# Small GpSimd memsets interleaved with the per-column indirect gathers in both edge phases

A Trainium2 kernel in raw Bass, reviewed for correctness before it was run.

## The reference

~~~python
import numpy as np
import jax
import jax.numpy as jnp
def _softmax(x, axis=-1):
    return jax.nn.softmax(x, axis=axis)
def _gelu(x):
    return jax.nn.gelu(x, approximate=True)
def _silu(x):
    return jax.nn.silu(x)
def _sigmoid(x):
    return jax.nn.sigmoid(x)
def _layernorm(x, axis=-1, eps=1e-05):
    m = jnp.mean(x, axis=axis, keepdims=True)
    v = jnp.var(x, axis=axis, keepdims=True)
    return (x - m) / jnp.sqrt(v + eps)
def _scatter_add(tgt, idx, src, axis=0):
    return tgt.at[idx].add(src)
def _segment_sum(src, seg, n):
    return jax.ops.segment_sum(src, seg, n)
kernel_name = 'mk_gnn_resnorm_d2_gnn_r8_0d7f06'
def setup_inputs(seed: int=0):
    np.random.seed(seed)
    _w = jnp.asarray
    def _rec_inputs():
        import jax
        import jax.numpy as jnp
        _gk = jax.random.key(seed)
        x = -0.000202 + 1 * jax.random.normal(jax.random.fold_in(_gk, 1), (12500, 128), jnp.float32)
        _s = jax.random.randint(jax.random.fold_in(_gk, 2), (100000,), 0, 12500, jnp.int32)
        _d = jax.random.randint(jax.random.fold_in(_gk, 3), (100000,), 0, 12500, jnp.int32)
        _loop = jnp.arange(12500, dtype=jnp.int32)
        src = jnp.concatenate([_s, _d, _loop])
        dst = jnp.concatenate([_d, _s, _loop])
        _o = jnp.argsort(dst, stable=True)
        src = src[_o]
        dst = dst[_o]
        edge_attr_128 = -4.21973e-05 + 0.999841 * jax.random.normal(jax.random.fold_in(_gk, 11), (212500, 128), jnp.float32)
        return (x, src, dst, edge_attr_128)
    x, src, dst, edge_attr_128 = _rec_inputs()
    def _L0_gnn_setup():
        import jax, jax.numpy as jnp
        import numpy as np
        NUM_HEADS = 8
        BN_EPS = 1e-05
        ATTN_EPS = 1e-06
        key = jax.random.key(seed)
        N, E, D = (6250, 75000, 128)
        ks = jax.random.split(key, 7)
        s = 1.0 / np.sqrt(D).astype(np.float32)
        return {'x': jax.random.normal(ks[0], (N, D), jnp.float32), 'edge_attr': jax.random.normal(ks[1], (E, D), jnp.float32), 'WQ': jax.random.normal(ks[2], (D, D), jnp.float32) * s, 'WK': jax.random.normal(ks[3], (D, D), jnp.float32) * s, 'WV': jax.random.normal(ks[4], (D, D), jnp.float32) * s, 'WE': jax.random.normal(ks[5], (D, D), jnp.float32) * s, 'bn_gamma': jnp.ones((D,), jnp.float32), 'bn_beta': jnp.zeros((D,), jnp.float32), 'edge_index': jax.random.randint(ks[6], (2, E), 0, N, dtype=jnp.int32)}
    _L0_gnn_all = _L0_gnn_setup()
    _L0_gnn_in = {k: v for k, v in _L0_gnn_all.items() if k in ('WQ', 'WK', 'WV', 'WE', 'bn_gamma', 'bn_beta')}
    del _L0_gnn_all
    def _L1_gnn_setup():
        import jax, jax.numpy as jnp
        import numpy as np
        NEG_SLOPE = 0.2
        BN_EPS = 1e-05
        SM_EPS = 1e-16
        def _bn_relu(h, gamma, beta):
            mu = h.mean(axis=0)
            var = ((h - mu) ** 2).mean(axis=0)
            return jax.nn.relu((h - mu) * jax.lax.rsqrt(var + BN_EPS) * gamma + beta)
        N, E, C = (6250, 100000, 128)
        key = jax.random.key(seed)
        ks = jax.random.split(key, 12)
        s = 1.0 / np.sqrt(C)
        return {'x': jax.random.normal(ks[0], (N, C), jnp.float32), 'edge_index': jax.random.randint(ks[1], (2, E), 0, N, jnp.int64), 'W': jax.random.uniform(ks[2], (C, C), jnp.float32, -s, s), 'att_src': jax.random.uniform(ks[3], (C,), jnp.float32, -s, s), 'att_dst': jax.random.uniform(ks[4], (C,), jnp.float32, -s, s), 'bias_gat': jnp.zeros((C,), jnp.float32), 'W1': jax.random.uniform(ks[5], (C, C), jnp.float32, -s, s), 'b1': jax.random.uniform(ks[6], (C,), jnp.float32, -s, s), 'g1': jnp.ones((C,), jnp.float32), 'be1': jnp.zeros((C,), jnp.float32), 'W2': jax.random.uniform(ks[7], (C, C), jnp.float32, -s, s), 'b2': jax.random.uniform(ks[8], (C,), jnp.float32, -s, s), 'g2': jnp.ones((C,), jnp.float32), 'be2': jnp.zeros((C,), jnp.float32)}
    _L1_gnn_all = _L1_gnn_setup()
    _L1_gnn_in = {k: v for k, v in _L1_gnn_all.items() if k in ('W', 'att_src', 'att_dst', 'bias_gat', 'W1', 'b1', 'g1', 'be1', 'W2', 'b2', 'g2', 'be2')}
    del _L1_gnn_all
    return {'x': x, 'src': src, 'dst': dst, 'edge_attr_128': edge_attr_128, 'L0_gnn_WQ': _L0_gnn_in['WQ'], 'L0_gnn_WK': _L0_gnn_in['WK'], 'L0_gnn_WV': _L0_gnn_in['WV'], 'L0_gnn_WE': _L0_gnn_in['WE'], 'L0_gnn_bn_gamma': _L0_gnn_in['bn_gamma'], 'L0_gnn_bn_beta': _L0_gnn_in['bn_beta'], 'L1_gnn_W': _L1_gnn_in['W'], 'L1_gnn_att_src': _L1_gnn_in['att_src'], 'L1_gnn_att_dst': _L1_gnn_in['att_dst'], 'L1_gnn_bias_gat': _L1_gnn_in['bias_gat'], 'L1_gnn_W1': _L1_gnn_in['W1'], 'L1_gnn_b1': _L1_gnn_in['b1'], 'L1_gnn_g1': _L1_gnn_in['g1'], 'L1_gnn_be1': _L1_gnn_in['be1'], 'L1_gnn_W2': _L1_gnn_in['W2'], 'L1_gnn_b2': _L1_gnn_in['b2'], 'L1_gnn_g2': _L1_gnn_in['g2'], 'L1_gnn_be2': _L1_gnn_in['be2']}
def reference(x, src, dst, edge_attr_128, L0_gnn_WQ, L0_gnn_WK, L0_gnn_WV, L0_gnn_WE, L0_gnn_bn_gamma, L0_gnn_bn_beta, L1_gnn_W, L1_gnn_att_src, L1_gnn_att_dst, L1_gnn_bias_gat, L1_gnn_W1, L1_gnn_b1, L1_gnn_g1, L1_gnn_be1, L1_gnn_W2, L1_gnn_b2, L1_gnn_g2, L1_gnn_be2):
    import jax
    import jax.numpy as jnp
    def _L0_gnn_ref(x, edge_attr, WQ, WK, WV, WE, bn_gamma, bn_beta, edge_index):
        import jax, jax.numpy as jnp
        import numpy as np
        NUM_HEADS = 8
        BN_EPS = 1e-05
        ATTN_EPS = 1e-06
        N, D = x.shape
        H = NUM_HEADS
        dh = D // H
        Q = (x @ WQ).reshape(N, H, dh)
        K = (x @ WK).reshape(N, H, dh)
        V = (x @ WV).reshape(N, H, dh)
        Eh = (edge_attr @ WE).reshape(-1, H, dh)
        src, dst = (edge_index[0], edge_index[1])
        score = K[src] * Q[dst] / jnp.sqrt(jnp.float32(dh)) * Eh
        score = jnp.exp(jnp.clip(score.sum(-1, keepdims=True), -5.0, 5.0))
        msg = V[src] * score
        wV = jax.ops.segment_sum(msg, dst, num_segments=N)
        Z = jax.ops.segment_sum(score, dst, num_segments=N)
        h_attn = (wV / (Z + ATTN_EPS)).reshape(N, D)
        h = x + h_attn
        mean = h.mean(axis=0)
        var = jnp.mean((h - mean) ** 2, axis=0)
        return (h - mean) * jax.lax.rsqrt(var + BN_EPS) * bn_gamma + bn_beta
    def _L1_gnn_ref(x, edge_index, W, att_src, att_dst, bias_gat, W1, b1, g1, be1, W2, b2, g2, be2):
        import jax, jax.numpy as jnp
        import numpy as np
        NEG_SLOPE = 0.2
        BN_EPS = 1e-05
        SM_EPS = 1e-16
        def _bn_relu(h, gamma, beta):
            mu = h.mean(axis=0)
            var = ((h - mu) ** 2).mean(axis=0)
            return jax.nn.relu((h - mu) * jax.lax.rsqrt(var + BN_EPS) * gamma + beta)
        N = x.shape[0]
        loops = jnp.arange(N, dtype=edge_index.dtype)
        src = jnp.concatenate([edge_index[0], loops])
        dst = jnp.concatenate([edge_index[1], loops])
        xl = x @ W
        a_src = xl @ att_src
        a_dst = xl @ att_dst
        e = jax.nn.leaky_relu(a_src[src] + a_dst[dst], NEG_SLOPE)
        m = jax.ops.segment_max(e, dst, num_segments=N)
        e = jnp.exp(e - m[dst])
        denom = jax.ops.segment_sum(e, dst, num_segments=N)
        alpha = e / (denom[dst] + SM_EPS)
        out = jax.ops.segment_sum(alpha[:, None] * xl[src], dst, num_segments=N) + bias_gat
        h = _bn_relu(out @ W1 + b1, g1, be1)
        h = _bn_relu(h @ W2 + b2, g2, be2)
        return h + x
    edge_index = jnp.stack([src, dst])
    x = _layernorm(x + _L0_gnn_ref(x, edge_attr_128, L0_gnn_WQ, L0_gnn_WK, L0_gnn_WV, L0_gnn_WE, L0_gnn_bn_gamma, L0_gnn_bn_beta, edge_index), axis=-1)
    x = _layernorm(x + _L1_gnn_ref(x, edge_index, L1_gnn_W, L1_gnn_att_src, L1_gnn_att_dst, L1_gnn_bias_gat, L1_gnn_W1, L1_gnn_b1, L1_gnn_g1, L1_gnn_be1, L1_gnn_W2, L1_gnn_b2, L1_gnn_g2, L1_gnn_be2), axis=-1)
    return x
_drawn_inputs = setup_inputs
def setup_inputs(seed=0):
    import zlib
    import numpy as np
    out = dict(_drawn_inputs(seed))
    spreads = {'L0_gnn_bn_gamma': (1.0, 0.2),
     'L0_gnn_bn_beta': (0.0, 0.1),
     'L1_gnn_bias_gat': (0.0, 0.8),
     'L1_gnn_g1': (1.0, 0.2),
     'L1_gnn_be1': (0.0, 0.279),
     'L1_gnn_g2': (1.0, 0.2),
     'L1_gnn_be2': (0.0, 0.1)}
    factors = {'L1_gnn_b1': 8.0, 'L1_gnn_b2': 8.0}
    for name, (base, spread) in spreads.items():
        noise = np.random.default_rng([zlib.crc32(name.encode()), seed]).standard_normal(out[name].shape)
        drawn = base * np.exp(spread * noise) if base else spread * noise
        out[name] = jnp.asarray(drawn.astype(out[name].dtype))
    for name, factor in factors.items():
        out[name] = (out[name] * factor).astype(out[name].dtype)
    return out
~~~

## The kernel before

This version passed the check below.

Parts that the change does not touch are left out, as marked.

~~~python
from contextlib import ExitStack
import concourse.bass as bass
from concourse import mybir
F32 = mybir.dt.float32
I32 = mybir.dt.int32
ALU = mybir.AluOpType
ACT = mybir.ActivationFunctionType
AX = mybir.AxisListType.X
P = 128
D = 128
H = 8
DH = D // H
N = 12500
E = 212500
G = 512
NG = -(-N // G)
NP = NG * G
T = G // P
NB = NP // P
CE = 512
K = CE // P
U, V = 8, 16
B = 8
STAGES = 3
NC = -(-(-(-E // CE)) // V) * V
CR = 104
CJ = NC // CR
W = 64
SG = N // NG
ROW1 = 132
LAST = E - (NC - 1) * CE
FAR_ROW = 32
SHIFTS = N // W + 1
FAR = 1.0e6
MASKED = -1.0e30
NORM_EPS = 1e-5
PIECES = ((0, 3), (3, 12), (12, NG))
DEN_PIECES = ((0, 2), (2, 9), (9, 17), (17, NG))
XK_PIECES = ((0, 2), (2, 6), (6, 11), (11, 18), (18, NG))
LEAD = 2
DMA_LEAD = 16
ATTN_EPS = 1e-6
SM_EPS = 1e-16
ROW0 = 2 * D + H
SLOPE = 0.2
CLIP = 5.0
# ... lines 47 to 61 left out
def counted(nc, ctx, m, name):
    m["used"].append(ctx.enter_context(nc.semaphore(name)))
# ... lines 64 to 117 left out
def build(nc, xt, xk, src_cols, dst_rows, dst_cols, edges, weights, vectors, out):
    with ExitStack() as ctx:
        def sb(name, shape, dt=F32):
            return ctx.enter_context(nc.sbuf_tensor(name, shape, dt))
        def dram(name, shape, dt=F32):
            return nc.dram_tensor(name, shape, dt, kind="Internal").ap()
# ... lines 124 to 132 left out
        m["inv_row1"] = dram("inv_row1", [NP])
        m["local_table"] = dram("local_table", [NC, CE])
        m["base_table"] = dram("base_table", [NC], I32)
        m["far_table"] = dram("far_table", [NC], I32)
        m["acc"] = sb("acc", [P, 2, NP])
        m["dst_local"] = sb("dst_local", [P, NC, K])
        m["base_row"] = sb("base_row", [P, NC + 1], I32)
        m["w"] = sb("w", [P, 7, D])
        m["vec"] = sb("vec", [P, 11])
        m["ident"] = sb("ident", [P, P])
        m["iota"] = sb("iota", [P, W])
        m["shifts"] = sb("shifts", [P, SHIFTS])
        m["used"] = []
        m["passed"] = ctx.enter_context(nc.semaphore("passed"))
        m["rows_in"] = [ctx.enter_context(nc.semaphore(f"rows_in{i}")) for i in range(V)]
        m["power"] = sb("power", [P, T])
        edges0(nc, m, xk, src_cols, dst_rows, dst_cols, edges, weights, vectors)
        far_windows0(nc, m, src_cols, edges)
        m["third"] = sb("third", [P, NP])
        m["raw"] = sb("raw", [P, 4, K, W])
        m["pw"] = sb("pw", [P, 2, K, W])
        m["off"] = sb("off", [P, K, W])
        spare = m["pw"].rearrange("p b k w -> p (b k w)")
        m["rate"] = spare[:, 0:NB]
        m["both"] = spare[:, NB:3 * NB].rearrange("p (n a) -> p n a", a=2)
        m["self_logit"] = spare[:, 3 * NB:4 * NB]
        nodes0(nc, m, xt)
        edges1(nc, m, src_cols)
        far_windows1(nc, m, src_cols)
        nodes1(nc, m, out)
def edges0(nc, m, xk, src_cols, dst_rows, dst_cols, edges, weights, vectors):
    with ExitStack() as ctx:
        sem = lambda name: counted(nc, ctx, m, name)
        sb = lambda name, shape, dt=F32: ctx.enter_context(nc.sbuf_tensor(name, shape, dt))
        ps = lambda name, shape: ctx.enter_context(nc.psum_tensor(name, shape, F32))
        acc = m["acc"]
        weights_in, rows_in, cols_in = sem("weights_in"), sem("rows_in"), sem("cols_in")
        xk_in = [sem(f"xk_in{piece}") for piece in range(len(XK_PIECES))]
        base_ready, base_stored, base_back = sem("base_ready"), sem("base_stored"), sem("base_back")
        ident_zero, made, step, scratch_free = sem("ident_zero"), sem("made"), sem("pro_step"), sem("scratch_free")
        projected, taken = sem("projected"), sem("taken")
        kv_stored = [sem(f"kv_stored{s}") for s in range(STAGES)]
        q_stored = [sem(f"q_stored{s}") for s in range(2)]
        rows = acc[0:CR, 0, 0:CJ * CE].rearrange("p (j e) -> p j e", e=CE)
        low = acc[0:CR, 0, CJ * CE:2 * CJ * CE].rearrange("p (j e) -> p j e", e=CE)
        rows_i = acc[0:CR, 0, 2 * CJ * CE:3 * CJ * CE].bitcast(I32).rearrange("p (j e) -> p j e", e=CE)
        cols_i = acc[:, 0, 3 * CJ * CE:3 * CJ * CE + NC * K].bitcast(I32).rearrange("p (c k) -> p c k", k=K)
        nodes_x = acc[:, 1, :].rearrange("p (g k q) -> p g k q", k=T, q=P)
        base_f = sb("base_f", [P, CJ])
        base_i = sb("base_i", [P, CJ], I32)
        far_f = sb("far_f", [P, CJ])
        far_i = sb("far_i", [P, CJ], I32)
        base_all_i = sb("base_all_i", [P, NC], I32)
        base_all = sb("base_all", [P, NC])
        far_row = sb("far_row", [P, NC + 1])
        kv_out = sb("kv_out", [P, STAGES, T, 2 * D])
        q_out = sb("q_out", [P, 2, T, D])
        kv_rows = m["kv_table"].rearrange("(g p k) d -> g p (k d)", k=T, p=P)
        q_rows = m["q_table"].rearrange("(g p k) d -> g p (k d)", k=T, p=P)
        src_in = [sem(f"src_in{i}") for i in range(2)]
        edge_in = [sem(f"edge_in{u}") for u in range(4)]
        window_in = [sem(f"window_in{u}") for u in range(4)]
        kv_in = m["rows_in"][0:U]
        local_in = [sem(f"local_in{u}") for u in range(4)]
        local_ready, local_stored, line_made = sem("local_ready"), sem("local_stored"), sem("line_made")
        hot_ready, hott_ready = sem("hot_ready"), sem("hott_ready")
        sums_out, turned = sem("sums_out"), sem("spread_and_turned")
        gated, scored = sem("gated"), sem("scored")
        weighed, valued, summed, added = sem("weighed"), sem("valued"), sem("summed"), sem("added")
        mult, clear = sem("mult"), sem("cleared")
        idx = sb("idx", [P, 2, B * K], I32)
        eat = sb("eat", [P, 4, CE])
        qw = sb("qw", [W, 4, D])
        local = sb("local", [W, 4, CE])
        line = sb("line", [P, 1])
        kv = sb("kv_g", [P, U, K, ROW0])
        hot = sb("hot", [P, 4, K, W])
        hott = sb("hott", [W, 2, CE])
        prod = sb("prod", [P, CE])
        score = sb("score", [P, 2, K * H])
        sums = sb("sums", [W, 2, D + H])
        ps_pair = ps("ps_pair", [P, 2, 2, CE])
        ps_eh = ps_pair[:, 0].rearrange("p b (k d) -> p b k d", d=D)
        ps_q = ps_pair[:, 1].rearrange("p b (k d) -> p b k d", d=D)
        ps_sum = ps("ps_sum", [P, 2, CE // 2])
        ps_turn = ps("ps_turn", [P, 2, CE])
        ps_iota = ps("ps_iota", [P, CE])[:, 0:W]
        regs = ctx.enter_context(ExitStack())
        block = ctx.enter_context(nc.Block())
        @block.sync
        def _(sp):
            sp.dma_start(rows_i, dst_rows.rearrange("(p j) e -> p j e", j=CJ)).then_inc(rows_in, 16)
            sp.dma_start(cols_i, dst_cols).then_inc(cols_in, 16)
            def load_src(first, i):
                sp.dma_start(idx[:, i], src_cols[:, bass.ds(first, B * K)]).then_inc(src_in[i], 16)
            def load_edges(c, u):
                sp.dma_start(eat[:, u % 4], edges[bass.ds(c, 1)].rearrange("a d e -> d (a e)")).then_inc(edge_in[u % 4], 16)
            bases = base_registers(sp, regs, V, "sp0_base")
            def load_window(u, j):
                base = known_base(nc, sp, bases[j])
                sp.dma_start(qw[:, u % 4], m["q_table"][bass.ds(base, W), :]).then_inc(window_in[u % 4], 16)
            def load_local(c, u):
                sp.dma_start(local[:, u % 4], m["local_table"][bass.ds(c, 1), :].partition_broadcast(W)).then_inc(local_in[u % 4], 16)
            load_src(0, 0)
            load_src(B * K, 1)
            sp.wait_ge(base_ready, 1)
            sp.dma_start(m["base_table"].rearrange("(p j) -> p j", j=CJ), base_i[0:CR, :]).then_inc(base_stored, 16)
            sp.dma_start(m["far_table"].rearrange("(p j) -> p j", j=CJ), far_i[0:CR, :]).then_inc(base_stored, 16)
            def store_kv(g):
                sp.wait_ge(taken, 2 * g + 2)
                sp.dma_start(kv_rows[g], kv_out[:, g % STAGES].rearrange("p k d -> p (k d)")).then_inc(kv_stored[g % STAGES], 16)
            sp.wait_ge(local_ready, 1)
            sp.dma_start(m["local_table"].rearrange("(p j) e -> p j e", j=CJ), low).then_inc(local_stored, 16)
            for g in range(6):
                store_kv(g)
            sp.wait_ge(base_stored, 32)
            sp.dma_start(m["base_row"][0:1, 0:NC], m["base_table"].unsqueeze(0)).then_inc(base_back, 16)
            sp.dma_start(m["base_row"][FAR_ROW:FAR_ROW + 1, 0:NC], m["far_table"].unsqueeze(0)).then_inc(base_back, 16)
            sp.dma_start(base_all_i[:], m["base_table"].partition_broadcast(P)).then_inc(base_back, 16)
            for g in range(6, NG):
                store_kv(g)
            sp.wait_ge(local_stored, 16)
            for u in range(4):
                load_local(u, u)
                load_edges(u, u)
            for g in range(NG):
                sp.wait_ge(taken, 2 * NG + g + 1)
                sp.dma_start(q_rows[g], q_out[:, g % 2].rearrange("p k d -> p (k d)")).then_inc(q_stored[g % 2], 16)
            sp.wait_ge(base_back, 48)
            for s in range(2):
                sp.wait_ge(q_stored[s], 16 * ((NG + 1 - s) // 2))
            load_bases(sp, m, bases[0:4], 0)
            for u in range(4):
                load_window(u, u)
            def body(c, v, peeled):
                if v == 0:
                    load_bases(sp, m, bases[0:V - 4] if peeled else bases, c + 4)
                sp.wait_ge(turned, c + 1)
                if not (peeled and c + 4 >= NC):
                    load_local(c + 4, v)
                    load_edges(c + 4, v)
                    load_window(v, v)
                if v % B == 5 and not (peeled and c + 11 >= NC):
                    sp.wait_ge(kv_in[7], landed(c, v % U, 16 * K, U))
                    load_src((c - v) * K + (v // B + 2) * (B * K), v // B)
            over_chunks(sp, body, NC, V)
        @block.gpsimd
        def _(pool):
            nc.gpsimd.memset(m["ident"][:], 0.0).then_inc(ident_zero, 1)
            pool.wait_ge(ident_zero, 1)
            nc.gpsimd.affine_select(out=m["ident"][:], in_=m["ident"][:], compare_op=ALU.not_equal, fill=1.0,
                                    base=0, pattern=[[-1, P]], channel_multiplier=1).then_inc(made, 1)
            nc.gpsimd.iota(m["iota"][:], pattern=[[1, W]], base=0, channel_multiplier=0,
                           allow_small_or_imprecise_dtypes=True).then_inc(made, 1)
            nc.gpsimd.iota(m["shifts"][:], pattern=[[W, SHIFTS]], base=0, channel_multiplier=0,
                           allow_small_or_imprecise_dtypes=True).then_inc(made, 1)
            nc.gpsimd.memset(m["power"][:], -0.5).then_inc(made, 1)
            nc.gpsimd.iota(line[:], pattern=[[0, 1]], base=0, channel_multiplier=1,
                           allow_small_or_imprecise_dtypes=True).then_inc(made, 1)
            pool.wait_ge(scratch_free, 1)
            pool.wait_ge(local_stored, 16)
            nc.gpsimd.memset(acc[:, 0], 0.0).then_inc(clear, 1)
            def gather(c, v, last=False):
                u, i = v % U, v // B
                if u == 0:
                    pool.wait_ge(src_in[i], landed(c, v, 16, V))
                alone(pool, m["passed"])
                for k in range(-(-LAST // P) if last else K):
                    nc.gpsimd.indirect_dma_start(
                        out=kv[:, u, k, 0:2 * D], out_offset=None, in_=m["kv_table"],
                        in_offset=bass.IndirectOffsetOnAxis(ap=idx[:, i, u * K + k:u * K + k + 1],
                                                            axis=0)).then_inc(kv_in[u], 16)
            for s in range(STAGES):
                pool.wait_ge(kv_stored[s], 16 * (-(-(NG - s) // STAGES)))
            for u in range(U):
                gather(u, u)
            def body(c, v, peeled):
                pool.wait_ge(summed, c + 1 + LEAD)
                gather(c + U, (v + U) % V, peeled and c + U == NC - 1)
            over_chunks(pool, body, NC - U, V)
            pool.wait_ge(made, 5)
            pool.wait_ge(clear, 1)
        @block.tensor
        def _(pe):
            lead(pe, [summed], LEAD)
            wkv = m["w"][:, WK:WV + 1, :].rearrange("p a d -> p (a d)")
            pe.wait_ge(weights_in, 32)
            for g in range(NG):
                for piece, (first, end) in enumerate(XK_PIECES):
                    if g == first:
                        pe.wait_ge(xk_in[piece], 16)
                if g >= 2:
                    pe.wait_ge(taken, 2 * g - 2)
                for k in range(T):
                    mm = nc.tensor.matmul(ps_pair[:, g % 2, k // 2, at(k % 2, 2 * D)], nodes_x[:, g, k], wkv, start=True, stop=True)
                    if k % 2 == 1:
                        mm.then_inc(projected, 1)
            for g in range(NG):
                pe.wait_ge(taken, 2 * NG - 2 + g // 2 * 2 if g < 4 else 2 * NG + g - 3)
                for k in range(T):
                    mm = nc.tensor.matmul(ps_pair[:, 1 - g % 4 // 2, g % 2, at(k, D)], nodes_x[:, g, k], m["w"][:, WQ], start=True, stop=True)
                mm.then_inc(projected, 1)
            pe.wait_ge(made, 5)
            pe.wait_ge(taken, 3 * NG)
            def spread_out(c, u, first=False):
                b = u % 2
                pe.wait_ge(edge_in[u % 4], landed(c, u % 4, 16, 4))
                if not first:
                    pe.wait_ge(gated, c - 1 + LEAD)
                for k in range(K):
                    nc.tensor.matmul(ps_eh[:, b, k], eat[:, u % 4, at(k, P)], m["w"][:, WE], start=True, stop=True)
                pe.wait_ge(window_in[u % 4], landed(c, u % 4, 16, 4))
                pe.wait_ge(hott_ready, c + 1)
                for k in range(K):
                    mm = nc.tensor.matmul(ps_q[:, b, k], hott[:, b, at(k, P)], qw[:, u % 4], start=True, stop=True)
                if first:
                    mm.then_inc(turned, 1)
            def sum_up(c, u):
                b = u % 2
                pe.wait_ge(hot_ready, c + 1)
                pe.wait_ge(valued, c + 1)
                pe.wait_ge(sums_out, c - 1 + LEAD)
                for k in range(K):
                    mm = nc.tensor.matmul(ps_sum[0:W, b, 0:D + H], hot[:, u % 4, k], kv[:, u, k, D:ROW0],
                                          start=(k == 0), stop=(k == K - 1))
                mm.then_inc(summed, 1)
            def turn_sums(c, u):
                b = u % 2
                pe.wait_ge(sums_out, c + 1 + LEAD)
                pe.wait_ge(added, c - 1 + LEAD)
                nc.tensor.matmul(ps_turn[:, b, 0:W], sums[:, b, 0:D], m["ident"][0:W, 0:W], start=True, stop=True)
                nc.tensor.matmul(ps_turn[0:H, b, W:2 * W], sums[:, b, D:D + H], m["ident"][0:W, 0:W],
                                 start=True, stop=True).then_inc(turned, 1)
            spread_out(0, 0, True)
            spread_out(1, 1, True)
            def body(c, u, peeled):
                sum_up(c, u)
                if not (peeled and c + 2 >= NC):
                    spread_out(c + 2, (u + 2) % U)
                turn_sums(c, u)
            over_chunks(pe, body, NC, U)
        @block.scalar
        def _(act):
            act.dma_start(m["w"][:], weights).then_inc(weights_in, 16)
            for piece, (first, end) in enumerate(XK_PIECES):
                act.dma_start(acc[:, 1, first * G:end * G], xk[:, first * G:end * G]).then_inc(xk_in[piece], 16)
            act.dma_start(m["vec"][:], vectors).then_inc(weights_in, 16)
            lead(act, [sums_out], LEAD)
# ... lines 381 to 497 left out
def far_windows0(nc, m, src_cols, edges):
    with ExitStack() as ctx:
        sem = lambda name: counted(nc, ctx, m, name)
        sb = lambda name, shape, dt=F32: ctx.enter_context(nc.sbuf_tensor(name, shape, dt))
        ps = lambda name, shape: ctx.enter_context(nc.psum_tensor(name, shape, F32))
# ... lines 503 to 518 left out
        def _(sp):
# ... lines 520 to 525 left out
            over_far_windows(sp, m, body)
        @block.gpsimd
        def _(pool):
            def body(c, j, visit):
                pool.wait_ge(src_in, visit * 16)
                alone(pool, m["passed"])
                for k in range(K):
                    nc.gpsimd.indirect_dma_start(
                        out=kv[:, k], out_offset=None, in_=m["kv_table"],
                        in_offset=bass.IndirectOffsetOnAxis(ap=idx[:, k:k + 1], axis=0)).then_inc(kv_in, 16)
# ... lines 536 to 609 left out
def one_over_deviation(nc, out, var, power):
    return nc.gpsimd.tensor_tensor(out, var, power, ALU.pow)
def nodes0(nc, m, xt):
    with ExitStack() as ctx:
        done_with, m["used"] = m["used"], []
        sem = lambda name: counted(nc, ctx, m, name)
        sb = lambda name, shape, dt=F32: ctx.enter_context(nc.sbuf_tensor(name, shape, dt))
        ps = lambda name, shape: ctx.enter_context(nc.psum_tensor(name, shape, F32))
# ... lines 618 to 654 left out
        def _(sp):
# ... lines 656 to 665 left out
            for s in range(4):
                sp.wait_ge(row_out[s], 16 * ((NG + 3 - s) // 4))
        @block.gpsimd
        def _(pool):
            for piece, (first, end) in enumerate(PIECES):
                pool.wait_ge(xt_in[piece], 16)
                for g in range(first, end):
                    pool.wait_ge(divided, g + 1)
                    nc.gpsimd.tensor_tensor(acc[:, 0, at(g, G)], acc[:, 0, at(g, G)], third[:, at(g, G)],
                                            ALU.add).then_inc(h_ready, 1)
            pool.wait_ge(bn_var, 1)
            one_over_deviation(nc, dev[:], mv[:, 1:2], m["power"][:, 0:1]).then_inc(bn_dev, 1)
            def put_aside(g):
                pool.wait_ge(scaled, g + 1)
                nc.gpsimd.tensor_copy(both[:, at(g, T)], xl[:, g % 4, :, D:D + 2]).then_inc(aside, 1)
            for g in range(NG):
                pool.wait_ge(ln_var, g + 1)
# ... lines 683 to 764 left out
                nc.vector.tensor_tensor(part, part, ps_wide[:, g % 2], ALU.mult).then_inc(divided, 1)
            def slice_stats(g):
                dve.wait_ge(h_ready, g + 1)
                nc.vector.bn_stats(stats[:, g], acc[:, 0, at(g, SG)]).then_inc(counted_slices, 1)
            for piece in range(3):
                invert(piece)
            dve.wait_ge(wa_made, 1)
            nc.vector.tensor_copy(waug[:, D:D + 2], ps_small[:, 1, 0:2]).then_inc(wa_ready, 1)
            for g in range(NG):
                if g == 4:
                    invert(3)
                divide(g)
                if g >= 2:
                    slice_stats(g - 2)
            slice_stats(NG - 2)
            slice_stats(NG - 1)
            dve.wait_ge(counted_slices, NG)
            do(nc.vector.bn_aggr(mv[:], stats[:].rearrange("p g s -> p (g s)")))
            nc.vector.tensor_scalar(mv[:, 1:2], mv[:, 1:2], NORM_EPS, None, ALU.add).then_inc(bn_var, 1)
            dve.wait_ge(bn_dev, 1)
            nc.vector.tensor_tensor(scale[:], dev[:], vec[:, GAMMA0:GAMMA0 + 1], ALU.mult).then_inc(scale_ready, 1)
            dve.wait_ge(scale_ready, 1)
            def add_x(g):
                if g >= 4:
                    dve.wait_ge(centred, g - 3)
                nc.vector.scalar_tensor_tensor(y[:, g % 4], acc[:, 0, at(g, G)], scale[:], third[:, at(g, G)], ALU.mult,
                                               ALU.add).then_inc(y_ready, 1)
            def add_eps(g):
                dve.wait_ge(var_made, g + 1)
                if g >= 2:
                    dve.wait_ge(ln_dev, g - 1)
                nc.vector.tensor_scalar(lvar[:, g % 2], ps_small[:, g % 2, 0:T], NORM_EPS, None, ALU.add).then_inc(ln_var, 1)
            def scale_rows(g):
                dve.wait_ge(ln_dev, g + 1)
                dve.wait_ge(rows_made, g + 1)
                if g >= 4:
                    dve.wait_ge(row_out[g % 4], 16 * (g // 4))
                    dve.wait_ge(aside, g - 3)
                nc.vector.tensor_tensor(xl[:, g % 4], ps_xl[:, at(g % 2, T), 0:ROW1],
                                        rate[:, at(g, T)].unsqueeze(2).to_broadcast([P, T, ROW1]), ALU.mult).then_inc(scaled, 1)
            do(nc.vector.tensor_tensor(shift[:], mv[:, 0:1], scale[:], ALU.mult))
            nc.vector.tensor_tensor(shift[:], vec[:, BETA0:BETA0 + 1], shift[:], ALU.subtract).then_inc(shift_ready, 1)
            add_x(0)
            dve.wait_ge(ct_made, 1)
            nc.vector.tensor_copy(ct[:], ps_small[:, 0, 0:1]).then_inc(ct_ready, 1)
            add_x(1)
            add_x(2)
            for g in range(NG):
                add_eps(g)
                if exists(g + 3):
                    add_x(g + 3)
                if g >= 1:
                    scale_rows(g - 1)
            scale_rows(NG - 1)
def edges1(nc, m, src_cols):
    with ExitStack() as ctx:
        sem = lambda name: ctx.enter_context(nc.semaphore(name))
        sb = lambda name, shape, dt=F32: ctx.enter_context(nc.sbuf_tensor(name, shape, dt))
        ps = lambda name, shape: ctx.enter_context(nc.psum_tensor(name, shape, F32))
        src_in = [sem(f"src1_in{i}") for i in range(2)]
        ad_in = [sem(f"ad_in{u}") for u in range(U)]
        xl_in = m["rows_in"]
        past = [16 * K * (NC // U) - (16 * (K - 1) if u == U - 1 else 0) if u < U else 0 for u in range(V)]
        summed_logit, leaky, off_ready, masked = sem("summed_logit"), sem("leaky"), sem("off_ready"), sem("masked")
        largest, turned, column = sem("largest"), sem("max_turned_and_spread"), sem("max_column")
        max_step, shifted = sem("max_step"), sem("shifted")
        weighed, summed, rescaled, added, set_up = sem("weighed1"), sem("summed1"), sem("rescaled"), sem("added1"), sem("set_up")
        max_written, slots_summed = sem("max_written"), sem("slots_summed")
        ad_turned, ad_copied, ad_stored = sem("ad_turned"), sem("ad_copied"), sem("ad_stored")
        self_step, self_ready, self_spread, self_kept = sem("self_step"), sem("self_ready"), sem("self_spread"), sem("self_kept")
        rate_spread, x1_ready, row_turned, row_kept = sem("rate_spread"), sem("x1_ready"), sem("row_turned"), sem("row_kept")
        x1_stored = [sem(f"x1_stored{b}") for b in range(NG // 5)]
        ones_set = sem("ones_set1")
        idx = sb("idx1", [P, 2, B * K], I32)
        adw = sb("adw", [P, U, W])
        xg = sb("xg", [P, V, K, ROW1])
        ones = m["w"][:, WQ]
        raw, off, pw = m["raw"], m["off"], m["pw"]
        top = sb("top", [P, 2, W])
        col = sb("col", [W, 2])
        newm = sb("newm", [P, 2, W])
        drop = sb("drop", [P, 2, W])
        pws = sb("pws", [P, 2, W])
        ps_lg = ps("ps_lg", [P, 4, G])
        lg, fade = ps_lg[:, :, 0:K * W].rearrange("p b (k w) -> p b k w", w=W), ps_lg[:, :, K * W:(K + 1) * W]
        ps_tops = ps("ps_tops", [P, 2, G])
        ps_top, ps_max = ps_tops[:, :, 0:P], ps_tops[:, :, P:P + W]
        ps_sum = ps("ps_sum1", [P, 2, CE // 2])
        ps_iota = ps("ps_iota1", [P, G])[:, 0:W]
        regs = ctx.enter_context(ExitStack())
        block = ctx.enter_context(nc.Block())
        acc, third = m["acc"], m["third"]
        rate, both, self_logit = m["rate"], m["both"], m["self_logit"]
        x1t = acc[:, 1].rearrange("p (g n) -> p g n", n=G)
        ad = off.rearrange("p k w -> p (k w)")[0:NB, 0:P]
        @block.sync
        def _(sp):
            def load_src(first, i):
                sp.dma_start(idx[:, i], src_cols[:, bass.ds(first, B * K)]).then_inc(src_in[i], 16)
            bases = base_registers(sp, regs, U, "sp1_base")
            def load_window(u):
                base = known_base(nc, sp, bases[u])
                sp.dma_start(adw[:, u], m["ad_row"][bass.ds(base, W)].partition_broadcast(P)).then_inc(ad_in[u], 16)
            load_src(0, 0)
            load_src(B * K, 1)
            load_bases(sp, m, bases, 0)
            sp.wait_ge(ad_copied, 1)
            sp.dma_start(m["ad_row"].rearrange("(n p) -> n p", p=P), ad).then_inc(ad_stored, 16)
            sp.wait_ge(x1_ready, 1)
            sp.dma_start(m["x1t_table"][:, at(0, G)], x1t[:, 0]).then_inc(x1_stored[0], 16)
            sp.wait_ge(ad_stored, 16)
            for u in range(U):
                load_window(u)
            for g in range(1, NG):
                sp.wait_ge(x1_ready, g + 1)
                sp.dma_start(m["x1t_table"][:, at(g, G)], x1t[:, g]).then_inc(x1_stored[g // 5], 16)
            def body(c, u, peeled):
                if u % U == 0 and not (peeled and c + U >= NC):
                    load_bases(sp, m, bases, c + U)
                sp.wait_ge(largest, c + 1)
                if not (peeled and c + U >= NC):
                    load_window(u % U)
                if u % B == 0 and not (peeled and c + 2 * B >= NC):
                    sp.wait_ge(xl_in[u + B - 1], landed(c, u, 16 * K, V) + past[u + B - 1])
                    load_src((c - u) * K + (u // B + 2) * (B * K), u // B)
            over_chunks(sp, body, NC, V)
            for finished in m["used"]:
                sp.sem_clear(finished)
        @block.gpsimd
        def _(pool):
            def gather(c, u, last=False):
                if u % B == 0:
                    pool.wait_ge(src_in[u // B], landed(c, u, 16, V))
                alone(pool, m["passed"])
                for k in range(-(-LAST // P) if last else K):
                    nc.gpsimd.indirect_dma_start(
                        out=xg[:, u, k], out_offset=None, in_=m["xl_table"],
                        in_offset=bass.IndirectOffsetOnAxis(ap=idx[:, u // B, u % B * K + k:u % B * K + k + 1],
                                                            axis=0)).then_inc(xl_in[u], 16)
            for u in range(V):
                gather(u, u)
            def body(c, u, peeled):
                pool.wait_ge(summed, c + 1 + LEAD)
                gather(c + V, u, peeled and c + V == NC - 1)
            over_chunks(pool, body, NC - V, V)
        @block.tensor
        def _(pe):
            lead(pe, [summed], LEAD)
            nc.tensor.matmul(ps_tops[0:NB, 0, 0:P], both[:, :, 1], m["ident"][:], start=True, stop=True).then_inc(ad_turned, 1)
            def spread_rate(g):
                if g >= 2:
                    pe.wait_ge(x1_ready, g - 1)
                for k in range(T):
                    mm = nc.tensor.matmul(ps_lg[:, g % 2, at(k, P)], rate[:, g * T + k:g * T + k + 1].to_broadcast([P, P]),
                                          m["ident"][:], start=True, stop=True)
                mm.then_inc(rate_spread, 1)
            def spread_self(g):
                pe.wait_ge(self_ready, 1)
                if g >= 2:
                    pe.wait_ge(self_kept, g - 1)
                for k in range(T):
                    mm = nc.tensor.matmul(ps_lg[:, 2 + g % 2, at(k, P)],
                                          self_logit[:, g * T + k:g * T + k + 1].to_broadcast([P, P]),
                                          m["ident"][:], start=True, stop=True)
                mm.then_inc(self_spread, 1)
            def turn_row(g):
                pe.wait_ge(x1_ready, g + 1)
                if g == 0:
                    pe.wait_ge(ad_copied, 1)
                if g >= 2:
                    pe.wait_ge(row_kept, g - 1)
                nc.tensor.matmul(ps_tops[:, g % 2], m["w"][:, W1G], x1t[:, g], start=True, stop=True).then_inc(row_turned, 1)
            spread_rate(0)
            for g in range(NG):
                spread_self(g)
                if exists(g + 1):
                    spread_rate(g + 1)
                turn_row(g)
            pe.wait_ge(row_kept, NG)
            def turn_top(c, u):
                pe.wait_ge(largest, c + 1)
                nc.tensor.matmul(ps_top[0:W, u % 2, 0:P], top[:, u % 2], m["ident"][:], start=True, stop=True).then_inc(turned, 1)
            def spread_max(c, u):
                pe.wait_ge(column, c + 1)
                mm = nc.tensor.matmul(ps_max[:, u % 2, 0:W], col[:, u % 2:u % 2 + 1].to_broadcast([W, P]),
                                      m["ident"][0:W, 0:W], start=True, stop=True)
                if isinstance(c, int) and c == NC - 1:
                    mm.then_inc(turned, 1)
            def sum_up(c, u):
                b = u % 2
                pe.wait_ge(slots_summed, c + 1)
                for k in range(K):
                    nc.tensor.matmul(ps_sum[:, b, 0:W], xg[:, u, k, 0:D], pw[:, b, k], start=(k == 0), stop=(k == K - 1))
                nc.tensor.matmul(ps_sum[:, b, W:2 * W], ones, pws[:, b], start=True, stop=True).then_inc(summed, 1)
            for c in range(3):
                turn_top(c, c)
                spread_max(c, c)
            turn_top(3, 3)
            sum_up(0, 0)
            def body(c, u, peeled):
                if not (peeled and c + 3 >= NC):
                    spread_max(c + 3, (u + 3) % V)
                if not (peeled and c + 4 >= NC):
                    turn_top(c + 4, (u + 4) % V)
                if not (peeled and c + 1 >= NC):
                    sum_up(c + 1, (u + 1) % V)
            over_chunks(pe, body, NC, V)
        @block.scalar
        def _(act):
            lead(act, [weighed], LEAD)
            act.wait_ge(ad_turned, 1)
            nc.scalar.copy(ad, ps_tops[0:NB, 0, 0:P]).then_inc(ad_copied, 1)
            for g in range(NG):
                act.wait_ge(self_spread, g + 1)
                act.wait_ge(x1_ready, g + 1)
# ... lines 980 to 1125 left out
def far_windows1(nc, m, src_cols):
    with ExitStack() as ctx:
        sem = lambda name: ctx.enter_context(nc.semaphore(name))
        sb = lambda name, shape, dt=F32: ctx.enter_context(nc.sbuf_tensor(name, shape, dt))
        ps = lambda name, shape: ctx.enter_context(nc.psum_tensor(name, shape, F32))
# ... lines 1131 to 1147 left out
        def _(sp):
# ... lines 1149 to 1153 left out
            over_far_windows(sp, m, body)
        @block.gpsimd
        def _(pool):
            def body(c, j, visit):
                pool.wait_ge(src_in, visit * 16)
                alone(pool, m["passed"])
                for k in range(K):
                    nc.gpsimd.indirect_dma_start(
                        out=xg[:, k], out_offset=None, in_=m["xl_table"],
                        in_offset=bass.IndirectOffsetOnAxis(ap=idx[:, k:k + 1], axis=0)).then_inc(xl_in, 16)
# ... lines 1164 to 1227 left out
def nodes1(nc, m, out):
    with ExitStack() as ctx:
        sem = lambda name: ctx.enter_context(nc.semaphore(name))
        sb = lambda name, shape, dt=F32: ctx.enter_context(nc.sbuf_tensor(name, shape, dt))
        ps = lambda name, shape: ctx.enter_context(nc.psum_tensor(name, shape, F32))
# ... lines 1233 to 1262 left out
        def _(sp):
# ... lines 1264 to 1278 left out
            for s in range(3):
                sp.wait_ge(out_stored[s], 16 * ((NG + 2 - s) // 3))
        @block.gpsimd
        def _(pool):
            for layer in range(2):
# ... lines 1284 to 1432 left out
_WEIGHTS = ["L0_gnn_WQ", "L0_gnn_WK", "L0_gnn_WV", "L0_gnn_WE", "L1_gnn_W", "L1_gnn_W1", "L1_gnn_W2"]
_VECTORS = ["L0_gnn_bn_gamma", "L0_gnn_bn_beta", "L1_gnn_att_src", "L1_gnn_att_dst", "L1_gnn_bias_gat", "L1_gnn_b1",
            "L1_gnn_g1", "L1_gnn_be1", "L1_gnn_b2", "L1_gnn_g2", "L1_gnn_be2"]
def kernel(**inputs):
# ... lines 1437 to 1454 left out
    args = [nc.dram_tensor(f"in_{n}", a.shape, mybir.dt.from_np(a.dtype), kind="ExternalInput").ap()
            for n, a in arrays.items()]
    out = nc.dram_tensor("out", (NP, D), F32, kind="ExternalOutput").ap()
# ... lines 1458 to 1461 left out
~~~

## The change

The change spaces out the indirect DMAs that GpSimd issues for the gathers of `edges0` and `edges1`. After each 128-row gather, GpSimd clears a private 32-column scratch tile (`rest0` or `rest1`). The engine thus does a short ordinary instruction between two descriptor-generation requests. Nothing reads the scratch, so the arithmetic and every existing semaphore count stay as they were.

~~~diff
--- before.py
+++ after.py
@@ -204,8 +204,9 @@
         eat = sb("eat", [P, 4, CE])
         qw = sb("qw", [W, 4, D])
         local = sb("local", [W, 4, CE])
         line = sb("line", [P, 1])
+        rest0 = sb("rest0", [P, 32])
         kv = sb("kv_g", [P, U, K, ROW0])
         hot = sb("hot", [P, 4, K, W])
         hott = sb("hott", [W, 2, CE])
         prod = sb("prod", [P, CE])
@@ -301,8 +302,9 @@
                     nc.gpsimd.indirect_dma_start(
                         out=kv[:, u, k, 0:2 * D], out_offset=None, in_=m["kv_table"],
                         in_offset=bass.IndirectOffsetOnAxis(ap=idx[:, i, u * K + k:u * K + k + 1],
                                                             axis=0)).then_inc(kv_in[u], 16)
+                    nc.gpsimd.memset(rest0[:], 0.0)
             for s in range(STAGES):
                 pool.wait_ge(kv_stored[s], 16 * (-(-(NG - s) // STAGES)))
             for u in range(U):
                 gather(u, u)
@@ -836,8 +838,9 @@
         x1_stored = [sem(f"x1_stored{b}") for b in range(NG // 5)]
         ones_set = sem("ones_set1")
         idx = sb("idx1", [P, 2, B * K], I32)
         adw = sb("adw", [P, U, W])
+        rest1 = sb("rest1", [P, 32])
         xg = sb("xg", [P, V, K, ROW1])
         ones = m["w"][:, WQ]
         raw, off, pw = m["raw"], m["off"], m["pw"]
         top = sb("top", [P, 2, W])
@@ -900,8 +903,9 @@
                     nc.gpsimd.indirect_dma_start(
                         out=xg[:, u, k], out_offset=None, in_=m["xl_table"],
                         in_offset=bass.IndirectOffsetOnAxis(ap=idx[:, u // B, u % B * K + k:u % B * K + k + 1],
                                                             axis=0)).then_inc(xl_in[u], 16)
+                    nc.gpsimd.memset(rest1[:], 0.0)
             for u in range(V):
                 gather(u, u)
             def body(c, u, peeled):
                 pool.wait_ge(summed, c + 1 + LEAD)
~~~

## The check

The check is the build for the chip, then a run in the instruction-level simulator with its race detector on. The run must end, and the outputs must be finite and agree with the reference within bounds. The ways it can end:

A. it passes
B. a data race: two accesses to the same memory (SBUF, PSUM or DRAM) that nothing orders, a PSUM bank conflict among them
C. a semaphore race: a wait that different increments can meet, or an increment or clear that is not ordered with a wait and can change what the wait sees
D. deadlock or hang: instructions wait on each other for ever, whether the build finds the cycle, the simulator stops, or the run times out
E. NaN or inf turns up in an output or on the way
F. wrong values: finite, but they differ from the reference by more than the check allows
G. a read of memory that was never written or still holds another tile's data, or an access out of bounds
H. the build refuses the kernel: no space, an operand or instruction that the hardware rules do not allow, or a check of the builder such as low-precision accumulation
I. the chip stops the program with an error

## The review, before the run

**What is new.** Two SBUF tiles of 128 bytes per partition are added, with one `nc.gpsimd.memset(restX[:], 0.0)` after each `indirect_dma_start` in the two main gather loops. The far-window gathers are unchanged. The memsets carry no `then_inc`.

**Space.** NG = 25, NP = 12800 and NC = 416.
- The persistent tensors are `acc` 102400 B, `dst_local` 6656, `w` 3584, `base_row` 1668 and about 1.6 KB of small ones, roughly 115.9 KB in all.
- `edges0` adds about 85.5 KB, chiefly `kv_g` 33792 and `kv_out` 12288. The total is near 201.5 KB of about 208 KiB usable, so `rest0` fits easily.
- `edges1` is tight. `third`, `raw`, `pw` and `off` add 58368 B. `xg` (33792), `adw` (2048) and the rest add about 38.2 KB. That makes about 212440 B, or about 212550 B with each tensor rounded to 32 B.
- With `rest1` the total is about 212680 B, which leaves roughly 150 B. It fits by this count, though allocations in omitted lines could change that.

**Operands.** A float32 memset over [128, 32] of SBUF on GpSimd is legal, aligned, in bounds and outside PSUM.

**Semaphore counts.** `kv_in[u]` and `xl_in[u]` still gain 16 per indirect DMA and 64 per chunk. The tail chunk still has ceil(LAST/128) DMAs: LAST = 212500 − 415·512 = 20, hence one DMA. `past` and `landed` need no change. No wait or clear is added, so there is no new semaphore race and no new cycle between engines.

**Gather buffers.** `kv[:, u, k]` is refilled after `pool.wait_ge(summed, c + 1 + LEAD)`, and `xg[:, u, k]` after the same form of wait in `edges1`. The memset touches neither tile. The `idx` slots are reloaded only after the gather's completion semaphore, as before.

**Values.** The scratch is never read, so NaN, stale data and wrong results are not in question.

**Ordering of the scratch writes.** This is the doubtful place. In one `gather` call the Pool stream is DMA k=0, memset `rest0`, DMA k=1, memset `rest0`, and so on. All memsets write the same 128×32 words.
- About 415·4 + 1 = 1661 such writes occur in each edge phase, one per indirect DMA, into a tile with a single slot.
- No memset increments a semaphore and Pool never waits for one to finish.
- `alone(pool, m["passed"])` and the `src_in` wait come before the loop over k. They cannot separate the memsets inside it. `summed` comes from PE and follows the gathers' data, not the memsets.
- The memset for k=1 therefore has only program order behind the memset for k=0.

The kernel does not treat program order as enough elsewhere. The `ident` memset has `.then_inc(ident_zero, 1)`, and Pool itself executes `pool.wait_ge(ident_zero, 1)` before `affine_select` touches the same tile. The pool block of `edges0` also has `pool.wait_ge(made, 5)` near its end, which is a wait on Pool's own completions. The Trainium skill's GPSIMD Engine Reference likewise says that consecutive Pool instructions are not a barrier and that completion only gates whatever waits on the semaphore.

On silicon the overlap is harmless, since each core rewrites its own 16 partitions in order with the same zeros. A detector that goes by happens-before does not look at the values. It would see two writes to identical bytes with no completion edge, at the second memset of the first gather.

**Counter-argument.** PE accumulates into `ps_sum` over k with no wait between matmuls, so the detector accepts some same-engine overwrites. If it accepts in-order write-after-write on GpSimd too, the version passes. PE accumulation is a distinct case, however, with in-order completion.

**End of block.** The last memsets are also unobserved when `rest0` is released and its bytes go to `third`. They depend on whatever the block exit drains.

**Least trust:** the unsemaphored `nc.gpsimd.memset(rest0[:], 0.0)` inside the k loop.

Chances: A 37%, B 51%, C 1%, D 2%, E 0.5%, F 1%, G 1%, H 6%, I 0.5%.

Forecast: B

## The result

The version failed with a data race.

~~~text
RaceCondition: Single-core race (core 0)
WRITE(rest0) without proper synchronization with prior op WRITE(rest0) which is Pool instruction #14, but this WRITE is only synchronized with Pool instructions through #5.
Prior Instruction I-715 :  PL Memset out=[dt.float32@rest0_set:[[32, 128], [1, 32]]] mode=Const constant=0 
Current Instruction I-719 :  PL Memset out=[dt.float32@rest0_set:[[32, 128], [1, 32]]] mode=Const constant=0 
~~~

## The repair

A later version passed the same check. Against the failing version:

~~~diff
--- before.py
+++ after.py
@@ -199,19 +199,19 @@
         sums_out, turned = sem("sums_out"), sem("spread_and_turned")
         gated, scored = sem("gated"), sem("scored")
         weighed, valued, summed, added = sem("weighed"), sem("valued"), sem("summed"), sem("added")
         mult, clear = sem("mult"), sem("cleared")
         idx = sb("idx", [P, 2, B * K], I32)
         eat = sb("eat", [P, 4, CE])
         qw = sb("qw", [W, 4, D])
         local = sb("local", [W, 4, CE])
         line = sb("line", [P, 1])
-        rest0 = sb("rest0", [P, 32])
+        rest0, rested0 = sb("rest0", [P, 32]), sem("rested0")
         kv = sb("kv_g", [P, U, K, ROW0])
         hot = sb("hot", [P, 4, K, W])
         hott = sb("hott", [W, 2, CE])
         prod = sb("prod", [P, CE])
         score = sb("score", [P, 2, K * H])
         sums = sb("sums", [W, 2, D + H])
         ps_pair = ps("ps_pair", [P, 2, 2, CE])
         ps_eh = ps_pair[:, 0].rearrange("p b (k d) -> p b k d", d=D)
         ps_q = ps_pair[:, 1].rearrange("p b (k d) -> p b k d", d=D)
@@ -287,29 +287,31 @@
                            allow_small_or_imprecise_dtypes=True).then_inc(made, 1)
             nc.gpsimd.iota(m["shifts"][:], pattern=[[W, SHIFTS]], base=0, channel_multiplier=0,
                            allow_small_or_imprecise_dtypes=True).then_inc(made, 1)
             nc.gpsimd.memset(m["power"][:], -0.5).then_inc(made, 1)
             nc.gpsimd.iota(line[:], pattern=[[0, 1]], base=0, channel_multiplier=1,
                            allow_small_or_imprecise_dtypes=True).then_inc(made, 1)
             pool.wait_ge(scratch_free, 1)
             pool.wait_ge(local_stored, 16)
             nc.gpsimd.memset(acc[:, 0], 0.0).then_inc(clear, 1)
+            lead(pool, [rested0], 1)
             def gather(c, v, last=False):
                 u, i = v % U, v // B
                 if u == 0:
                     pool.wait_ge(src_in[i], landed(c, v, 16, V))
                 alone(pool, m["passed"])
                 for k in range(-(-LAST // P) if last else K):
                     nc.gpsimd.indirect_dma_start(
                         out=kv[:, u, k, 0:2 * D], out_offset=None, in_=m["kv_table"],
                         in_offset=bass.IndirectOffsetOnAxis(ap=idx[:, i, u * K + k:u * K + k + 1],
                                                             axis=0)).then_inc(kv_in[u], 16)
-                    nc.gpsimd.memset(rest0[:], 0.0)
+                    pool.wait_ge(rested0, c * K + k + 1)
+                    nc.gpsimd.memset(rest0[:], 0.0).then_inc(rested0, 1)
             for s in range(STAGES):
                 pool.wait_ge(kv_stored[s], 16 * (-(-(NG - s) // STAGES)))
             for u in range(U):
                 gather(u, u)
             def body(c, v, peeled):
                 pool.wait_ge(summed, c + 1 + LEAD)
                 gather(c + U, (v + U) % V, peeled and c + U == NC - 1)
             over_chunks(pool, body, NC - U, V)
             pool.wait_ge(made, 5)
@@ -833,19 +835,19 @@
         weighed, summed, rescaled, added, set_up = sem("weighed1"), sem("summed1"), sem("rescaled"), sem("added1"), sem("set_up")
         max_written, slots_summed = sem("max_written"), sem("slots_summed")
         ad_turned, ad_copied, ad_stored = sem("ad_turned"), sem("ad_copied"), sem("ad_stored")
         self_step, self_ready, self_spread, self_kept = sem("self_step"), sem("self_ready"), sem("self_spread"), sem("self_kept")
         rate_spread, x1_ready, row_turned, row_kept = sem("rate_spread"), sem("x1_ready"), sem("row_turned"), sem("row_kept")
         x1_stored = [sem(f"x1_stored{b}") for b in range(NG // 5)]
         ones_set = sem("ones_set1")
         idx = sb("idx1", [P, 2, B * K], I32)
         adw = sb("adw", [P, U, W])
-        rest1 = sb("rest1", [P, 32])
+        rest1, rested1 = sb("rest1", [P, 32]), sem("rested1")
         xg = sb("xg", [P, V, K, ROW1])
         ones = m["w"][:, WQ]
         raw, off, pw = m["raw"], m["off"], m["pw"]
         top = sb("top", [P, 2, W])
         col = sb("col", [W, 2])
         newm = sb("newm", [P, 2, W])
         drop = sb("drop", [P, 2, W])
         pws = sb("pws", [P, 2, W])
         ps_lg = ps("ps_lg", [P, 4, G])
@@ -889,28 +891,30 @@
                     load_window(u % U)
                 if u % B == 0 and not (peeled and c + 2 * B >= NC):
                     sp.wait_ge(xl_in[u + B - 1], landed(c, u, 16 * K, V) + past[u + B - 1])
                     load_src((c - u) * K + (u // B + 2) * (B * K), u // B)
             over_chunks(sp, body, NC, V)
             for finished in m["used"]:
                 sp.sem_clear(finished)
         @block.gpsimd
         def _(pool):
+            lead(pool, [rested1], 1)
             def gather(c, u, last=False):
                 if u % B == 0:
                     pool.wait_ge(src_in[u // B], landed(c, u, 16, V))
                 alone(pool, m["passed"])
                 for k in range(-(-LAST // P) if last else K):
                     nc.gpsimd.indirect_dma_start(
                         out=xg[:, u, k], out_offset=None, in_=m["xl_table"],
                         in_offset=bass.IndirectOffsetOnAxis(ap=idx[:, u // B, u % B * K + k:u % B * K + k + 1],
                                                             axis=0)).then_inc(xl_in[u], 16)
-                    nc.gpsimd.memset(rest1[:], 0.0)
+                    pool.wait_ge(rested1, c * K + k + 1)
+                    nc.gpsimd.memset(rest1[:], 0.0).then_inc(rested1, 1)
             for u in range(V):
                 gather(u, u)
             def body(c, u, peeled):
                 pool.wait_ge(summed, c + 1 + LEAD)
                 gather(c + V, u, peeled and c + V == NC - 1)
             over_chunks(pool, body, NC - V, V)
         @block.tensor
         def _(pe):
             lead(pe, [summed], LEAD)
~~~

## Which parts matter

Each of these was run through the same check:

- only the part of the repair at lines 208 to 208 (from `rest0 = sb("rest0", [P, 32])`) of the failing version: failed with a data race, as before
- only the part of the repair at lines 842 to 842 (from `rest1 = sb("rest1", [P, 32])`) of the failing version: failed with a data race, as before
- the repair without its part at lines 296 to 296 (from `def gather(c, v, last=False):`) of the failing version: deadlocked ("DeadlockException: Deadlock detected! / simulate(): machine quiescent with 13 timeline(s) still parked — deadlock: /   core 0 I-11233: parked on SemWait { wait: SyncWait { sync_type: semaphore, id: 159, ant_name: Some("spread_and_turned"), wait_mode: sem_ge_reg, wait_value: None, wait_reg: Some("SP_tmp_262") }, receive_overhead_ns: 0 }")
- the repair without its part at lines 306 to 306 (from `nc.gpsimd.memset(rest0[:], 0.0)`) of the failing version: failed with a data race, as before
- the repair without its part at lines 898 to 898 (from `def gather(c, u, last=False):`) of the failing version: deadlocked ("DeadlockException: Deadlock detected! / simulate(): machine quiescent with 47 timeline(s) still parked — deadlock: /   core 0 I-11411: parked on SemWait { wait: SyncWait { sync_type: semaphore, id: 239, ant_name: Some("largest"), wait_mode: sem_ge_reg, wait_value: None, wait_reg: Some("SP_tmp_5567") }, receive_overhead_ns: 0 }")
- the repair without its part at lines 907 to 907 (from `nc.gpsimd.memset(rest1[:], 0.0)`) of the failing version: failed with a data race, as before

## Why

**The fault.** The change puts `nc.gpsimd.memset(rest0[:], 0.0)` after every `indirect_dma_start` in the k loop of `gather` in `edges0`. It puts the same line with `rest1` in `edges1`. Each scratch tile has one buffer, so every memset of a phase writes the same 128×32 words.

None of these memsets increments a semaphore. Between two memsets of one `gather` call there is only the next indirect DMA, which increments `kv_in[u]`. Pool does not wait on `kv_in[u]` inside that loop. The waits on `src_in` and the call to `alone` stand before the loop, and `summed` counts PE's work. The second write to `rest0` therefore follows the first by program order alone.

**The message.** It says this directly. The current operation is I-719, a Pool memset of `rest0`. The prior one is I-715, also a Pool memset of `rest0` and Pool instruction #14. The later write is "only synchronized with Pool instructions through #5". Program order on Pool does not count for the detector here. The first two memsets of the first gather would already be such a pair, but the message does not tie its numbers to a trip, and `alone` is left out above, so they are not counted out.

**What removes it.** The memset lines now read `pool.wait_ge(rested0, c * K + k + 1)` and then a memset with `.then_inc(rested0, 1)`, and likewise for `rested1`. Before memset (c, k), c·K + k memsets have been issued. With a lead of 1, the threshold is met only when all of them have completed. The last chunk (c = 415) issues only k = 0: its threshold is 415·4 + 1 = 1661, and 1660 earlier memsets plus the lead give 1661. The repair without this part in either phase still fails with a data race. So `rest1` has the same fault, and the first run merely stopped at `rest0`.

**The supporting parts.** Declaring `rested0` or `rested1` alone changes nothing, as those two runs show, but the other lines need the names.

`lead(pool, [rested0], 1)` is required by the chosen threshold and has no part in the race. In code order, Pool reaches `pool.wait_ge(rested0, 1)` in its first gather. The only other increment of `rested0` is on the memset in the next line, behind that wait on the same engine. Without the lead Pool waits for its own later instruction, no further gather is issued, and the other engines run dry.

The printed deadlock shows SP on `spread_and_turned`, which is `sp.wait_ge(turned, c + 1)`. Beyond its first two increments, `turned` comes from `turn_sums`, which PE runs after `sum_up`, and `sum_up` reads the gathered `kv`. The run without `rested1`'s lead deadlocks in the same way, with SP on `largest`. That `lead` adds its third argument to the semaphore is inferred from its use, since its body is left out above.

**Cure or silence.** The repair adds a real completion edge between every two writes, so the race is gone and not hidden. The last memset of each phase still has no wait after it, and the repaired version passes, so the check finds no second fault there.

**Not settled.** The wait and the increment were never tried apart. Giving each memset its own words, or choosing thresholds that need no lead, was not run. What the waits cost in time is not shown.

## On a chip

Most likely only the checker objects: every memset writes the same zeros and no line shown reads `rest0` or `rest1`, so any overlap leaves the same bytes. This rests on the code and on the Trainium skill's GPSIMD Engine Reference, by which each Q7 core works through its own 16 partitions and starts the next instruction after finishing its share of the last one. No run on a chip is shown.

## The review in hindsight

The review forecast B and named the cause. The deciding step was "The memset for k=1 therefore has only program order behind the memset for k=0", reached by eliminating `alone`, `src_in` and `summed` as possible orderings. It was supported by the kernel's own habit of having Pool wait on `ident_zero` before it touches `ident` again.

The odds stayed close, 51 to 37, because of the counter-argument that PE accumulates into `ps_sum` with no wait between matmuls. The review answered that PE is "a distinct case" but still left A high. The code offered more on the other side: VectorE also waits on its own increments, as in `dve.wait_ge(counted_slices, NG)` and `dve.wait_ge(scale_ready, 1)`. These self-waits stand before reads of what was written and not before plain rewrites, but self-waits on two elementwise engines are still better evidence for a GpSimd rewrite than a PSUM accumulation group is.

The "End of block" question about the last memset, which the review left to the block exit, brought no failure: the repaired version adds no wait after it and passes.

## What to carry to other kernels

When a filler or delay instruction is added to an engine's stream, treat its scratch output as a buffer like any other: check what orders two writes to the same bytes, even on the same engine and even if nobody reads the tile. On GpSimd this check did not accept program order for that. If the edge is a semaphore that the instruction itself raises, work out the threshold of the very first trip, because a threshold of 1 waited for in front of that instruction, with no lead, makes the engine wait for its own next instruction. When a change repeats a pattern in several phases, repair every copy, since the check may stop at the first, as it did here.
